# A change to a kernel

A Trainium2 kernel in raw Bass. Each change is traced through the code before it is run; then its result is given, and at the end why.

## The inputs

The reference program's inputs, by name, type and shape:

~~~text
L0_attn_hidden_states: float32 [2, 512, 256]
L0_attn_W_qkvz: float32 [256, 12288]
L0_attn_W_ba: float32 [256, 64]
L0_attn_conv_weight: float32 [8192, 4]
L0_attn_A_log: float32 [32]
L0_attn_dt_bias: float32 [32]
L0_attn_norm_weight: float32 [128]
L0_attn_W_out: float32 [4096, 256]
L0_ffn_positions: int32 [2, 128]
L0_ffn_ln1_w: float32 [256]
L0_ffn_ln2_w: float32 [256]
L0_ffn_q_w: float32 [3072, 256]
L0_ffn_kv_w: float32 [4160, 256]
L0_ffn_o_w: float32 [256, 2048]
L0_ffn_gate_w: float32 [16, 256]
L0_ffn_w1: float32 [16, 352, 256]
L0_ffn_w2: float32 [16, 256, 176]
L0_ffn_sh_gu_w: float32 [704, 256]
L0_ffn_sh_down_w: float32 [256, 352]
~~~

## The kernel

This version passes the check below. Parts that the changes do not touch are left out, as marked.

~~~python
from contextlib import ExitStack
import concourse.bass as bass
from concourse import mybir
P = 128
B, S, H = 2, 512, 256
TOK = B * S
NT = TOK // P
HK = H // P
NK, NV, D = 16, 32, 128
R = NV // NK
CH = 64
TAPS = 4
BL = 32
SB = 16
NC = B * R
STEPS = S // CH
NH = 16
ATT_SCALE = (128 + 64) ** -0.5
E, I, TOPK, SHI = 16, 176, 4, 352
# ... lines 20 to 29 left out
def build(nc, d, out, debug=None):
# ... lines 31 to 34 left out
    with ExitStack() as ctx:
# ... lines 36 to 39 left out
        ps = ctx.enter_context(nc.psum_tensor("ps", [P, 8, 512], F32))
        ident = sb("ident", [P, P])
        total = sb("total", [P, NT, H])
# ... lines 43 to 96 left out
        before = early("before", [P, E, E])
# ... lines 98 to 120 left out
        cw = sb("cw", [P, 4, TAPS])
        normw = sb("normw", [P, 1])
        cv = sb("cv", [P, 4, S])
        kT = sb("kT", [P, 2, TOK])
        qT = sb("qT", [P, TOK])
        vT = sb("vT", [P, 2, S])
        sz = sb("sz", [P, 2, B, R * D])
        junk_x = sb("junk_x", [P, NC, D])
        gh = sb("gh", [P, 2, R, 4, NT])
# ... lines 130 to 137 left out
        nrm = sb("nrm", [P, 2, NT])
        rk2 = sb("rk2", [P, NT])
        rq = sb("rq", [P, 2, NT])
        cb = sb("cb", [P, R, 2, NT])
        qg = sb("qg", [P, 2, R, TOK])
        MTc = sb("MTc", [P, R, NT, BL])
        MTbd = sb("MTbd", [P, R, NT, P])
        T64 = MTbd
        MOFF = sb("MOFF", [P, R, NT, P])
# ... lines 147 to 153 left out
        Tc = sb("Tc", [P, R, NT, BL])
        Xc = MTc
        TTbd = sb("TTbd", [P, R, NT, P])
        BK = sb("BK", [P, R, NT, CH + D])
        AW = sb("AW", [P, 2, R, NT, CH + D])
        vs = sb("vs", [P, 2, R, NT, D])
# ... lines 160 to 162 left out
        xT = sb("xT", [P, 2, R, TOK])
        ss2 = sb("ss2", [P, 2, R, NT])
        rms2 = sb("rms2", [P, R, NT])
        rr2 = sb("rr2", [P, R, NT])
        names = ["s_const", "s_x", "s_stat", "s_sd", "s_rstd", "s_xn", "s_ssq", "s_rms", "s_rrms", "s_xr",
                 "s_tr", "s_trE", "s_ba", "s_baE", "s_g1", "s_g2", "s_g3", "s_dch", "s_g", "s_cum", "s_G", "s_grT",
                 "s_grE", "s_st", "s_eps",
# ... lines 170 to 176 stand in the diff
                 "s_gate", "s_sqx", "s_x2", "s_xE", "s_zero", "s_rezero", "s_wo", "s_wo1", "s_woE",
                 "s_end"]
        sm = {n: sem(n) for n in names}
# ... lines 180 to 186 left out
        def section_end_sync(sp, dmas):
            for s, v in dmas:
                sp.wait_ge(sm[s], v)
            sp.wait_ge(sm["s_end"], 4)
            sp.sem_clear(range(s_first, s_last + 1))
            for who in go:
                sp.sem_inc(go[who], 1)
        def gdn_bodies(eng, body):
            with eng.Fori(0, NK // 2 - 1) as i:
                body(i, 0, False)
# ... lines 197 to 204 stand in the diff
        def _(sp):
            dma = sp.dma_start
            xv = d["x"].rearrange("(t p) h -> p t h", p=P)
            for i in range(2):
                dma(total[:, 4 * i:4 * i + 4, :], xv[:, 4 * i:4 * i + 4, :]).then_inc(sm["s_x"], 16)
# ... lines 210 to 217 left out
            sp.wait_ge(sm["s_grE"], 2)
# ... lines 219 to 222 left out
            sp.wait_ge(sm["s_qk"], 4)
            dma(wqk[:], d["wqk"][1]).then_inc(sm["s_ld"], 16)
            section_end_sync(sp, [("s_ld", 16)])
            with sp.Fori(0, NH) as h:
                sp.wait_ge(sm["s_v"], 2)
                dma(wv[:], d["wv"][1:][bass.ds(h, 1)]).then_inc(sm["s_ld"], 16)
                sp.wait_ge(sm["s_qk"], 4)
                dma(wqk[:], d["wqk"][2:][bass.ds(h, 1)]).then_inc(sm["s_ld"], 16)
                sp.wait_ge(sm["s_o"], 4)
# ... lines 232 to 234 left out
            with sp.Fori(0, NG) as i:
                for j in range(FG):
                    sp.wait_ge(sm["s_gu"], 2 * j + 2)
                    dma(w13[:, j], d["w13"][1:][bass.ds(i, 1), :, j]).then_inc(sm["s_ld"], 16)
                sp.wait_ge(sm["s_dn"], NT)
# ... lines 240 to 244 left out
            for t, n in first:
                dma(t[:], d[n][0] if n in ("wA", "cw", "wz", "wout") else d[n]).then_inc(sm["s_w"], 16)
            def decays_of(h):
                rows = grow_dram.rearrange("(k r) (t c i) -> k c r t i", r=R, c=2, i=CH)
                for c in range(2):
                    src = rows[h, c] if isinstance(h, int) else rows[h, c].squeeze(0)
                    dma(Gbc[c * CH:(c + 1) * CH], src.partition_broadcast(CH)).then_inc(sm["s_gl"], 16)
            def exponentials_of(h):
                rows = erow_dram.rearrange("(k r) n -> k r n", r=R)
                src = rows[h] if isinstance(h, int) else rows[h].squeeze(0)
                dma(Ebc[:], src.partition_broadcast(P)).then_inc(sm["s_gl"], 16)
            decays_of(0)
            exponentials_of(0)
            def blocks_out_and_back():
                for r in range(R):
                    sp.wait_ge(sm["s_mt"], r + 1)
                    dma(mt_dram[r].rearrange("t p i -> p t i"), MTc[:, r]).then_inc(sm["s_mtst"], 16)
                sp.wait_ge(sm["s_mtst"], 16 * R)
# ... lines 263 to 266 left out
                sp.wait_ge(sm["s_solve"], 1)
# ... lines 268 to 271 left out
                sp.wait_ge(sm["s_tbst"], 16 * 2 * R)
                for r in range(R):
                    dma(Tq[:, r], tb_dram[r].rearrange("t q s (i j) -> (q s i) t j", j=SB)).then_inc(sm["s_tq"], 16)
# ... lines 275 to 281 stand in the diff
                    dma(wz[:], d["wz"][slot(1)]).then_inc(sm["s_ld"], 16)
                    sp.wait_ge(sm["s_wo"], NT)
                    dma(wout[:], d["wout"][slot(1)]).then_inc(sm["s_ld"], 16)
            sp.wait_ge(sm["s_gm"], 1)
            decays_of(1)
            sp.wait_ge(sm["s_qg"], R)
            sp.wait_ge(sm["s_pre"], 1)
# ... lines 289 to 292 left out
            def gdn_body(i, par, last):
                if not last:
# ... lines 295 to 297 left out
                    sp.wait_ge(sm["s_qg"], R)
# ... lines 299 to 302 left out
                else:
                    sp.wait_ge(sm["s_wo"], NT)
# ... lines 305 to 308 left out
            dma(out.rearrange("(t p) h -> p t h", p=P), total[:]).then_inc(sm["s_st"], 16)
            sp.wait_ge(sm["s_st"], 16)
        @block.tensor
        def _(pe):
            mm = pe.matmul
# ... lines 314 to 330 left out
            mm(ps[:, 1, 0:NT * NV], cum_mask[:], g_all, start=True, stop=True).then_inc(sm["s_cum"], 1)
# ... lines 332 to 432 left out
            def flow_bank(flow, evacuated):
                if len(flow) >= 2:
                    s, v = flow[-2]
                    pe.wait_ge(sm[s], v)
                flow.append(evacuated)
                return 6 + (len(flow) - 1) % 2
            def transposes(bank, sources, s):
                for i, src in enumerate(sources):
                    last = pe.transpose(ps[:, bank, i * P:(i + 1) * P], src, ident[:])
# ... lines 442 to 448 stand in the diff
                last.then_inc(sm["s_A"], 1)
            def key_products(nx):
                pe.wait_ge(sm["s_silu"], 4)
# ... lines 452 to 457 left out
                last.then_inc(sm["s_kq"], 1)
# ... lines 459 to 464 left out
            def turn_values(flow, u):
                pe.wait_ge(sm["s_silu"], 5 + u)
# ... lines 467 to 476 left out
            def turn_outputs(flow, m):
                pe.wait_ge(sm["s_gate"], 2 * m + 2)
                bank = flow_bank(flow, ("s_xE", m + 1))
                transposes(bank, [xo[:, m % 2, b * R + r, :] for r in range(R) for b in range(B)], "s_x")
            def output_product(par, t):
# ... lines 482 to 488 stand in the diff
                for r in range(R):
                    for sname, v in ready:
                        pe.wait_ge(sm[sname], v(r))
                    for t in range(NT):
# ... lines 493 to 503 stand in the diff
                    r, m = u // 4, u % 4
                    pe.wait_ge(sm["s_pbE"], r + 1)
                    bank = flow_bank(flow, (("s_yE", "s_yF")[u % 2], u // 2 + 1))
                    for i in range(2):
                        last = mm(ps[:, bank, i * (CH + D):(i + 1) * (CH + D)], T64[:, r, 2 * m + i, :],
# ... lines 509 to 512 left out
            for u in range(4):
                project(flow, u)
            key_products(0)
            for n in range(2):
# ... lines 517 to 531 stand in the diff
            def gdn_body(i, par, last_body):
                nx = 1 - par
                flow = []
                def pre(f, *a):
                    if not last_body:
                        f(*a)
# ... lines 538 to 548 left out
                def new_state(n, b):
                    if n:
                        pe.wait_ge(sm["s_R"], 2 * (n - 1) + b + 1)
# ... lines 552 to 556 left out
                def chunk_output(n, b):
                    m, rows, at = n // 2, slice((n % 2) * CH, (n % 2 + 1) * CH), b * S + n * CH
                    if n == STEPS - 1:
                        pe.wait_ge(sm["s_R"], 2 * (n - 1) + b + 1)
# ... lines 561 to 568 left out
                def beside_residuals(n):
# ... lines 570 to 574 left out
                    if n == 2:
                        pre(key_products, nx)
                    if n == 3:
# ... lines 578 to 585 stand in the diff
                    if n == 7:
                        turn_outputs(flow, 2)
                        gate_product(flow, 3)
                def beside_states(n):
# ... lines 590 to 592 left out
                    if n == 2:
                        for k in range(2):
                            pre(turn_queries, flow, k)
                        for k in range(2):
                            pre(turn_keys, flow, nx, k)
# ... lines 598 to 608 stand in the diff
                            key_state(n, b)
                    beside_residuals(n)
                    if n < STEPS - 1:
                        for b in range(B):
                            new_state(n, b)
# ... lines 614 to 630 stand in the diff
            for t in range(NT):
                output_product(0, t)
            section_end(pe, "pe")
        @block.scalar
        def _(act):
            fn = act.activation
            act.wait_ge(sm["s_eps"], 2)
            act.wait_ge(sm["s_stat"], 1)
            fn(sd[:], mv[:, :, 1], ACT.Sqrt, bias=eps5[:]).then_inc(sm["s_sd"], 1)
            for t in range(NT):
# ... lines 641 to 643 left out
                fn(junk[:], xn[:, t, :], ACT.Square, accum_out=ssq[:, t:t + 1]).then_inc(sm["s_ssq"], 1)
            act.wait_ge(sm["s_ssq"], NT)
            fn(rms[:], ssq[:], ACT.Sqrt, bias=eps6[:], scale=1.0 / H).then_inc(sm["s_rms"], 1)
            for i in range(4):
                act.wait_ge(sm["s_tr"], i + 1)
                fn(xnT[:, i // 2, (i % 2) * 512:(i % 2 + 1) * 512], ps[:, i, :], ACT.Copy).then_inc(sm["s_trE"], 1)
            act.wait_ge(sm["s_g1"], 2)
            fn(gb[:], gb[:], ACT.Exp, scale=-1.0).then_inc(sm["s_g2"], 1)
            fn(gs[:], ba[:, :, 0:NV], ACT.Exp, scale=-1.0).then_inc(sm["s_g2"], 1)
            fn(alog[:], alog[:], ACT.Exp).then_inc(sm["s_g2"], 1)
            act.wait_ge(sm["s_g2"], 3)
            fn(gb[:], gb[:], ACT.Ln, bias=1.0).then_inc(sm["s_g3"], 1)
            act.wait_ge(sm["s_G"], 2)
            fn(ga[:], G[:], ACT.Exp).then_inc(sm["s_g2"], 1)
            fn(gc[:], gc[:], ACT.Exp).then_inc(sm["s_g2"], 1)
            act.wait_ge(sm["s_grT"], 2)
            fn(growT[:], ps[0:NV, 3:5, :].rearrange("p a n -> p (a n)"), ACT.Copy).then_inc(sm["s_grE"], 1)
            fn(erowT[:], ps[0:NV, 3:5, :].rearrange("p a n -> p (a n)"), ACT.Exp).then_inc(sm["s_grE"], 1)
            section_end(act, "act")
            def take_qk():
                for j in range(4):
                    act.wait_ge(sm["s_qk"], j + 1)
                    dst = (aqT, akT)[j // 2]
                    fn(dst[:, (j % 2) * 512:(j % 2 + 1) * 512], ps[:, 6 + j % 2, :], ACT.Copy).then_inc(sm["s_qkE"], 1)
            take_qk()
            section_end(act, "act")
            with act.Fori(0, NH) as h:
                for b in range(B):
                    act.wait_ge(sm["s_bias"], b + 1)
                    for qt in range(4):
                        u = 4 * b + qt
                        fn(prob[:, u, 0:(qt + 1) * P], score(b, qt), ACT.Exp, bias=bias[:, u:u + 1],
                           scale=ATT_SCALE, accum_out=psums[:, u:u + 1]).then_inc(sm["s_exp"], 1)
                    if b == 0:
                        take_qk()
                for b in range(B):
                    for kt in range(4):
                        act.wait_ge(sm["s_pT"], 4 * b + kt + 1)
                        fn(probT[:, 4 * b + kt, kt * P:S], ps[:, 3 * b + kt % 3, kt * P:S], ACT.Copy).then_inc(sm["s_pTE"], 1)
                for b in range(B):
                    act.wait_ge(sm["s_pv"], b + 1)
                    fn(attT[:, b * S:(b + 1) * S], ps[:, 6 + b, :], ACT.Copy).then_inc(sm["s_pvE"], 1)
                section_end(act, "act")
            for t in range(NT):
                if t:
                    act.wait_ge(sm["s_ssq"], t)
                fn(junk[:], hid[:, t, :], ACT.Square, accum_out=ssq[:, t:t + 1]).then_inc(sm["s_ssq"], 1)
            act.wait_ge(sm["s_ssq"], NT)
            fn(rms[:], ssq[:], ACT.Sqrt, bias=eps6[:], scale=1.0 / H).then_inc(sm["s_rms"], 1)
            for i in range(4):
                act.wait_ge(sm["s_tr"], i + 1)
                k, n = i // 2, i % 2
                fn(xrT[:, k, n * 512:(n + 1) * 512], ps[:, i, :], ACT.Copy, scale=ln2[:, k:k + 1]).then_inc(sm["s_trE"], 1)
            act.wait_ge(sm["s_g1"], 1)
            fn(lg[:], lg[:], ACT.Exp).then_inc(sm["s_g2"], 1)
            section_end(act, "act")
            with act.Fori(0, NG) as i:
                for u in range(2 * FG):
# ... lines 702 to 704 left out
                    fn(sg[:, u % 2, :], ps[:, 3 * (u % 2), :], ACT.Silu).then_inc(sm["s_sg"], 1)
                section_end(act, "act")
            def tap(u, bank):
                i = (1, 0, 2, 3)[u // 2]
                act.wait_ge(sm["s_A"], u + 1)
# ... lines 710 to 721 stand in the diff
                fn(dec[:], dec[:], ACT.Exp).then_inc(sm["s_E"], 1)
            def query_squares(n, bank):
                act.wait_ge(sm["s_qt"], n + 1)
                for t in range(4 * n, 4 * n + 4):
# ... lines 726 to 731 stand in the diff
                fn(nrm[:], ss[:], ACT.Sqrt, bias=eps6[:]).then_inc(sm["s_nrm"], 1)
            def output_rms(par):
                fn(rms2[:], ss2[:, 1 - par], ACT.Sqrt, bias=eps6[:], scale=1.0 / D).then_inc(sm["s_nrm"], 1)
            def gate_silu(m, bank):
# ... lines 736 to 738 left out
                fn(sz[:, m % 2].rearrange("p b d -> p (b d)"), ps[:, bank, :], ACT.Silu).then_inc(sm["s_zE"], 1)
# ... lines 740 to 747 left out
            def outputs_turned(par, m, bank):
                act.wait_ge(sm["s_x"], m + 1)
                dst = xT[:, par].rearrange("p r (b n) -> p (r b) n", b=B)[:, :, m * P:(m + 1) * P]
                fn(dst, ps[:, bank, :].rearrange("p (a n) -> p a n", a=NC), ACT.Copy, scale=normw[:]).then_inc(sm["s_xE"], 1)
            def take_x(r, src, dst):
                act.wait_ge(sm[src], r + 1)
                fn(Xc[:, r], ps[:, 4 + r, 0:256].rearrange("p (t c) -> p t c", c=BL), ACT.Copy).then_inc(sm[dst], 1)
            def last_blocks(r):
                act.wait_ge(sm["s_pb"], r + 1)
                act.wait_ge(sm["s_t64"], r + 1)
                for q in (1, 3):
                    last = fn(T64[q * BL:(q + 1) * BL, r, :, (q - 1) * BL:q * BL],
                              ps[q * BL:(q + 1) * BL, 4 + r, 256:512].rearrange("p (t c) -> p t c", c=BL), ACT.Copy)
                last.then_inc(sm["s_pbE"], 1)
            def take_products(u, nx):
                r, m = u // 4, u % 4
                act.wait_ge(sm["s_y"], u + 1)
                fn(AW[:, nx, r, 2 * m:2 * m + 2, :],
# ... lines 766 to 773 stand in the diff
                for u in range(0, 8, 2):
                    take_products(u, nx)
            def bank_in(order, x):
                return {"p0": 4, "p1": 5}[x] if x in ("p0", "p1") else 6 + order.index(x) % 2
            order = flow_order(True, False)
            act.wait_ge(sm["s_w"], 16 * 10)
            decays()
            for u in range(4):
                tap(u, bank_in(order, "p%d" % u))
                silu(u, 0)
# ... lines 784 to 797 stand in the diff
                nx = 1 - par
                order = flow_order(not last_body)
                def bank(x):
                    return bank_in(order, x)
                def taps(*units):
                    for u in units:
                        if not last_body:
                            tap(u, bank("p%d" % u))
                def silus(*units):
# ... lines 807 to 812 stand in the diff
                silus(3)
                if not last_body:
                    query_squares(0, bank("q0"))
# ... lines 816 to 843 stand in the diff
            section_end(act, "act")
        @block.vector
        def _(dve):
            tt, ts, stt = dve.tensor_tensor, dve.tensor_scalar, dve.scalar_tensor_tensor
            steps = [0]
            def step(ins):
                steps[0] += 1
                ins.then_inc(sm["s_dch"], 1)
                dve.wait_ge(sm["s_dch"], steps[0])
# ... lines 853 to 863 left out
            for t in range(NT):
                ts(xn[:, t, :], total[:, t, :], mv[:, t, 0:1], rstd[:, t:t + 1], ALU.subtract,
                   ALU.mult).then_inc(sm["s_xn"], 1)
            dve.wait_ge(sm["s_rms"], 1)
            step(dve.reciprocal(rrms[:], rms[:]))
            for t in range(NT):
                ts(xr[:, t, :], xn[:, t, :], rrms[:, t:t + 1], None, ALU.mult).then_inc(sm["s_xr"], 1)
            dve.wait_ge(sm["s_const"], 16 * 11)
            for i in range(4):
                dve.wait_ge(sm["s_tr"], 5 + i)
                k, n = i // 2, i % 2
                ts(xrT[:, k, n * 512:(n + 1) * 512], ps[:, 4 + i, :], ln1[:, k:k + 1], None,
                   ALU.mult).then_inc(sm["s_trE"], 1)
# ... lines 877 to 880 left out
            tt(gb[:], ga[:], gc[:], ALU.max).then_inc(sm["s_g1"], 1)
# ... lines 882 to 887 left out
            stt(g[:], ga[:], -1.0, alog[:].unsqueeze(1).broadcast_to([P, NT, NV]), ALU.mult,
                ALU.mult).then_inc(sm["s_g"], 1)
# ... lines 890 to 973 left out
            with dve.Fori(0, NG) as i:
                for u in range(2 * FG):
# ... lines 976 to 979 left out
                    tt(su[:, n, :], ps[:, 3 * n + 1, :], sg[:, n, :], ALU.mult).then_inc(sm["s_su"], 1)
                    dve.wait_ge(sm["s_su"], u + 1)
                    tt(act_t[:, j, n * 512:(n + 1) * 512], ps[:, 3 * n + 2, :], su[:, n, :],
                       ALU.mult).then_inc(sm["s_act"], 1)
                for t in range(NT):
                    dve.wait_ge(sm["s_dn"], t + 1)
                    tt(total[:, t, :], ps[:, 6 + t % 2, 0:H], total[:, t, :], ALU.add).then_inc(sm["s_dnE"], 1)
                end()
            def convolve(u, bank):
                i = (1, 0, 2, 3)[u // 2]
                for k in range(1, TAPS):
                    if k == 1:
                        dve.wait_ge(sm["s_tap"], u + 1)
                    else:
                        dve.wait_ge(sm["s_taps"], 2 * u + k - 1)
# ... lines 995 to 1000 stand in the diff
                    last = tt(dec[:, r], dec[:, r], gh[:, nx, r, 0, :].unsqueeze(2).broadcast_to([P, NT, CH]), ALU.subtract)
                last.then_inc(sm["s_gsub"], 1)
                dve.tensor_copy(eglast[:, nx], Ebc[:].rearrange("p r (a i) -> p r a i", i=CH)[:, :, :, CH - 1])\
                    .then_inc(sm["s_pre"], 1)
            kq = ps[:, 4:6, :].rearrange("p a (t m i) -> p (a t) m i", m=2, i=CH)
            def key_lengths(nx):
                dve.wait_ge(sm["s_kq"], 1)
                step(tt(diag_k[:], kq[:, :, 0, :], eye_c[:].unsqueeze(1).broadcast_to([P, NT, CH]), ALU.mult))
                dve.tensor_reduce(ss[:, 0, :], diag_k[:], AX.X, ALU.add).then_inc(sm["s_ssk"], 1)
# ... lines 1010 to 1016 stand in the diff
                    rows, w = slice(q * BL, (q + 1) * BL), (q % 2) * BL
                    last = stt(MTc[rows, r], kq[rows, :, 0, w:w + BL], -1.0, dec[rows, r, :, w:w + BL], ALU.mult, ALU.mult)
                last.then_inc(sm["s_mt"], 1)
            def beside_and_attention(r):
                for q in (0, 2):
                    rows = slice(q * BL, (q + 1) * BL)
# ... lines 1023 to 1043 stand in the diff
                    dve.wait_ge(sm["s_blk"], 16 * 4)
                step(tt(Tprod[:, 0:i, 0:i], Tb[:, 0:i, 0:i].rearrange("p j c -> p c j"),
                        blk[:, 0:i, i].unsqueeze(1).broadcast_to([P, i, i]), ALU.mult))
                last = dve.tensor_reduce(Tb[:, i, 0:i], Tprod[:, 0:i, 0:i], AX.X, ALU.add)
# ... lines 1048 to 1056 left out
            def solved_blocks(r):
                dve.wait_ge(sm["s_tq"], 32)
                step(tt(Tc[:, r].rearrange("p t (w j) -> p t w j", w=2), Tq[:, r].unsqueeze(2).broadcast_to([P, NT, 2, SB]),
                        half[:].unsqueeze(1).unsqueeze(3).broadcast_to([P, NT, 2, SB]), ALU.mult))
                transposed_blocks(r, "s_tt")
            def blocks_of_32(r):
                dve.wait_ge(sm["s_pa"], r + 1)
                dve.copy_predicated(Tc[:, r].rearrange("p t c -> p (t c)"), m16[:], ps[:, 4 + r, 256:512])\
                    .then_inc(sm["s_paE"], 1)
                dve.wait_ge(sm["s_paE"], r + 1)
# ... lines 1067 to 1070 left out
            def take_products(u, nx):
                r, m = u // 4, u % 4
                dve.wait_ge(sm["s_y"], u + 1)
                dve.tensor_copy(AW[:, nx, r, 2 * m:2 * m + 2, :],
                                ps[:, 6 + u % 2, 0:2 * (CH + D)].rearrange("p (t d) -> p t d", t=2)).then_inc(sm["s_yF"], 1)
            def output_scale(v):
                dve.wait_ge(sm["s_nrm"], v)
                step(dve.reciprocal(rr2[:], rms2[:]))
            def add_output(t):
                dve.wait_ge(sm["s_wo"], t + 1)
# ... lines 1081 to 1087 stand in the diff
            dve.wait_ge(sm["s_zero"], 3)
            step(dve.tensor_copy(gh[:, 0].rearrange("p r c t -> p (r c t)"), all_gates[:, 0, :]))
            decay_exponents(0)
            order = flow_order(True, False)
            def bank_in(order, x):
                return {"p0": 4, "p1": 5}[x] if x in ("p0", "p1") else 6 + order.index(x) % 2
            for u in range(4):
                convolve(u, bank_in(order, "p%d" % u))
            key_lengths(0)
# ... lines 1097 to 1114 stand in the diff
            dve.wait_ge(sm["s_gl"], 16 * 6)
            decay_exponents(1, 2)
            for r in range(R):
                solved_blocks(r)
# ... lines 1119 to 1123 left out
            def gdn_body(i, par, last_body):
                nx = 1 - par
                order = flow_order(not last_body)
                def bank(x):
                    return bank_in(order, x)
                def residuals(n, b):
# ... lines 1130 to 1134 left out
                    last.then_inc(sm["s_R"], 1)
# ... lines 1136 to 1159 left out
                def pre(f, *a):
                    if not last_body:
                        f(*a)
                def conv(*units):
                    for u in units:
                        if not last_body:
                            convolve(u, bank("p%d" % u))
                def solve_rows(a, b):
                    for k in range(a, b):
                        pre(solve_row, k)
                for n in range(STEPS):
# ... lines 1171 to 1173 left out
                    if n == 0:
                        conv(0)
                    if n == 1:
                        conv(3)
                    if n and n % 2 == 0:
                        gate(n // 2 - 1)
# ... lines 1180 to 1188 stand in the diff
                    if n == 0:
                        conv(1, 2)
                    if n == 2:
# ... lines 1192 to 1217 stand in the diff
                    dve.wait_ge(sm["s_gl"], 48)
                    dve.wait_ge(sm["s_R"], 2 * (STEPS - 1))
# ... lines 1220 to 1231 stand in the diff
            gdn_bodies(dve, gdn_body)
            output_scale(1)
            for t in range(NT):
                add_output(t)
            end()
        @block.gpsimd
        def _(pool):
# ... lines 1239 to 1249 left out
            tt = pool.tensor_tensor
            def mask_decays():
                for r in range(R):
                    last = tt(dec[:, r], Gbc[:, r], e_neg[:].unsqueeze(1).broadcast_to([P, NT, CH]), ALU.add)
                last.then_inc(sm["s_gm"], 1)
            def prepare(nx):
                pool.wait_ge(sm["s_silu"], 4)
                for r in range(R):
                    tt(qg[:, nx, r], qT[:], Ebc[:, r], ALU.mult).then_inc(sm["s_qg"], 1)
                pool.wait_ge(sm["s_qg"], R)
                for i, q in enumerate((1, 3)):
                    pool.memset(MTbd[q * BL:(q + 1) * BL, :, :, (q - 1) * BL:q * BL], 0.0).then_inc(sm["s_rezero"], 1)
                    pool.wait_ge(sm["s_rezero"], i + 1)
                for r in range(R):
                    pool.wait_ge(sm["s_mt"], r + 1)
                    for q in range(4):
                        rows = slice(q * BL, (q + 1) * BL)
                        if r or q:
                            pool.wait_ge(sm["s_bd"], 4 * r + q)
                        pool.tensor_copy(MTbd[rows, r, :, q * BL:(q + 1) * BL], MTc[rows, r]).then_inc(sm["s_bd"], 1)
                pool.wait_ge(sm["s_bd"], 4 * R)
            pool.wait_ge(sm["s_w"], 16 * 10)
            pool.wait_ge(sm["s_gl"], 16 * 3)
            mask_decays()
            for x in (MTbd, MOFF, TTbd):
                pool.memset(x[:], 0.0).then_inc(sm["s_zero"], 1)
            for x in (xT[:, 1], ss2[:, 1]):
# ... lines 1277 to 1279 left out
            pool.wait_ge(sm["s_gl"], 16 * 6)
# ... lines 1281 to 1283 left out
            def gdn_body(i, par, last_body):
                if not last_body:
                    prepare(1 - par)
                    pool.wait_ge(sm["s_gl"], 48)
# ... lines 1288 to 1333 left out
def constants():
# ... lines 1335 to 1342 left out
    row, col = i[:, None] % BL, np.arange(BL)[None]
# ... lines 1344 to 1355 left out
        "before": np.tile((e[None] < e[:, None]).astype(np.float32), (P, 1, 1)),
# ... lines 1357 to 1371 left out
~~~

## The check

Each version is built for the chip and then run in the instruction-level simulator with its race detector on. The run must end, and the outputs must be finite and agree with the reference within bounds. A version can fail by a data race, a semaphore race, a deadlock, NaN or inf, wrong values, a read of memory that it has not written, or a refusal by the build. The simulator fills memory that was never written with NaN and refuses most reads of bytes that still belong to an earlier tile.

## Change 1, to the kernel above

~~~diff
--- before.py
+++ after.py
@@ -170,7 +170,7 @@
                  "s_w", "s_qk", "s_qkE", "s_v", "s_vE", "s_sc", "s_msk", "s_max", "s_bias", "s_exp", "s_rec",
                  "s_prob", "s_pT", "s_pTE", "s_pv", "s_pvE", "s_o", "s_oE", "s_ld",
                  "s_gu", "s_sg", "s_su", "s_act", "s_dn", "s_dnE",
-                 "s_A", "s_tap", "s_taps", "s_conv", "s_silu", "s_gm", "s_gsub", "s_E", "s_gl", "s_pre", "s_kq", "s_ssk",
+                 "s_A", "s_raw", "s_vconv", "s_vtaps", "s_cb", "s_ovs", "s_tap", "s_taps", "s_conv", "s_silu", "s_gm", "s_gsub", "s_E", "s_gl", "s_pre", "s_kq", "s_ssk",
                  "s_kt", "s_kd", "s_qt", "s_sqq", "s_vt", "s_vTE", "s_nrm", "s_rr", "s_mt", "s_mtst", "s_blk", "s_solve",
                  "s_tbst", "s_tq", "s_at", "s_bd", "s_z", "s_zE", "s_qg", "s_tt", "s_xa", "s_xaE", "s_pa", "s_paE",
                  "s_tt2", "s_t64", "s_xb", "s_xbE", "s_pb", "s_pbE", "s_y", "s_yE", "s_yF", "s_p1", "s_R", "s_p2", "s_S", "s_O",
@@ -197,8 +197,10 @@
                 body(i, 1, False)
             body(NK // 2 - 1, 0, False)
             body(NK // 2 - 1, 1, True)
+        def output_bank(t):
+            return t % 2 + (4 if t < 4 else 0)
         def flow_order(prepares, scans=True):
-            order = ("p2 p3 z0 q0 q1 k0 k1 x0 p4 p5 z1 p6 v0 v1 p7 x1 z2 v2 v3 x2 z3 x3 y0 y1 y2 y3 y4 y5 y6 y7").split()
+            order = ("p2 p3 z0 q0 q1 k0 k1 x0 p4 p5 z1 x1 z2 x2 z3 v0 v1 p6 p7 x3 v2 v3 y0 y1 y2 y3 y4 y5 y6 y7").split()
             return [x for x in order if (scans if x[0] in "zx" else prepares)]
         block = ctx.enter_context(nc.Block())
         @block.sync
@@ -275,7 +277,8 @@
             def ahead(slot, new_z):
                 sp.wait_ge(sm["s_A"], 8)
                 dma(wA[:], d["wA"][slot(2)]).then_inc(sm["s_ld"], 16)
-                sp.wait_ge(sm["s_conv"], 8)
+                sp.wait_ge(sm["s_conv"], 4)
+                sp.wait_ge(sm["s_vconv"], 4)
                 dma(cw[:], d["cw"][slot(2)]).then_inc(sm["s_ld"], 16)
                 if new_z:
                     sp.wait_ge(sm["s_z"], 4)
@@ -442,7 +445,7 @@
                 last.then_inc(sm[s], 1)
             def project(flow, u):
                 i, b = (1, 0, 2, 3)[u // 2], u % 2
-                bank = 4 + u if u < 2 else flow_bank(flow, ("s_conv", u + 1))
+                bank = 4 + u if u < 2 else flow_bank(flow, ("s_conv", u + 1) if u < 4 else ("s_raw", u - 3))
                 for k in range(HK):
                     last = mm(ps[:, bank, :], wA[:, k, i * P:(i + 1) * P], xnT[:, k, b * S:(b + 1) * S],
                               start=(k == 0), stop=(k == HK - 1))
@@ -482,7 +485,7 @@
                 if t >= 2:
                     pe.wait_ge(sm["s_woE"], t - 1)
                 for r in range(R):
-                    last = mm(ps[:, 4 + t % 2, r * H:(r + 1) * H], xT[:, 1 - par, r, t * P:(t + 1) * P],
+                    last = mm(ps[:, output_bank(t), r * H:(r + 1) * H], xT[:, 1 - par, r, t * P:(t + 1) * P],
                               wout[:, r, :], start=True, stop=True)
                 last.then_inc(sm["s_wo"], 1)
             def level(lhs, rhs, at, s, ready):
@@ -493,11 +496,13 @@
                         last = mm(ps[:, 4 + r, at + t * BL:at + (t + 1) * BL], lhs[:, r, t, :], rhs[:, r, t, :],
                                   start=True, stop=True)
                     last.then_inc(sm[s], 1)
+            def first_products():
+                level(MTbd, Tc, 0, "s_xa", [("s_bd", lambda r: 4 * R), ("s_tt", lambda r: r + 1)])
             def blocks_of_32():
-                level(MTbd, Tc, 0, "s_xa", [("s_bd", lambda r: 4 * R), ("s_tt", lambda r: r + 1)])
                 level(TTbd, Xc, 256, "s_pa", [("s_xaE", lambda r: r + 1)])
+            def beside_products():
+                level(MOFF, Tc, 0, "s_xb", [("s_paE", lambda r: r + 1)])
             def chunks_from_32():
-                level(MOFF, Tc, 0, "s_xb", [("s_paE", lambda r: r + 1)])
                 level(TTbd, Xc, 256, "s_pb", [("s_xbE", lambda r: r + 1), ("s_tt2", lambda r: r + 1)])
             def solve_products(flow):
                 for u in range(R * NT // 2):
@@ -517,15 +522,18 @@
                 turn_queries(flow, n)
             for n in range(2):
                 turn_keys(flow, 0, n)
-            for u in (4, 5, 6):
+            for u in (4, 5):
                 project(flow, u)
             for u in (0, 1):
                 turn_values(flow, u)
-            project(flow, 7)
+            for u in (6, 7):
+                project(flow, u)
             for u in (2, 3):
                 turn_values(flow, u)
             pe.wait_ge(sm["s_at"], R)
+            first_products()
             blocks_of_32()
+            beside_products()
             chunks_from_32()
             solve_products(flow)
             section_end(pe, "pe")
@@ -578,8 +586,6 @@
                         turn_outputs(flow, 0)
                     if n == 4:
                         gate_product(flow, 1)
-                    if n == 5:
-                        pre(turn_values, flow, 1)
                     if n == 6:
                         turn_outputs(flow, 1)
                         gate_product(flow, 2)
@@ -598,11 +604,6 @@
                     if n == 3:
                         for u in (4, 5):
                             pre(project, flow, u)
-                    if n == 4:
-                        pre(project, flow, 6)
-                        pre(turn_values, flow, 0)
-                    if n == 5:
-                        pre(project, flow, 7)
                 for n in range(STEPS):
                     if n:
                         for b in range(B):
@@ -614,17 +615,26 @@
                     beside_states(n)
                     for b in range(B):
                         chunk_output(n, b)
-                    if n == 6:
+                    if n == 5:
                         for t in range(4):
                             output_product(par, t)
-                        for u in (2, 3):
-                            pre(turn_values, flow, u)
-                        for t in range(4, 8):
-                            output_product(par, t)
+                pe.wait_ge(sm["s_woE"], 4)
+                pre(first_products)
+                pe.wait_ge(sm["s_R"], 2 * (STEPS - 1))
+                for t in (4, 5):
+                    output_product(par, t)
+                pre(blocks_of_32)
+                for u in (0, 1):
+                    pre(turn_values, flow, u)
+                for u in (6, 7):
+                    pre(project, flow, u)
                 turn_outputs(flow, 3)
-                pe.wait_ge(sm["s_woE"], NT)
-                pre(blocks_of_32)
+                pre(beside_products)
+                for t in (6, 7):
+                    output_product(par, t)
                 pre(chunks_from_32)
+                for u in (2, 3):
+                    pre(turn_values, flow, u)
                 pre(solve_products, flow)
                 section_end(pe, "pe")
             gdn_bodies(pe, gdn_body)
@@ -710,12 +720,17 @@
                 if u >= 4:
                     act.wait_ge(sm["s_silu"], u - 3)
                 fn(cv[:, u % 4, :], ps[:, bank, :], ACT.Copy, scale=cw[:, i, TAPS - 1:TAPS]).then_inc(sm["s_tap"], 1)
+                if u >= 4:
+                    if u >= 6:
+                        act.wait_ge(sm["s_vt"], u - 5)
+                    fn(vT[:, u % 2, :], ps[:, bank, :], ACT.Copy).then_inc(sm["s_raw"], 1)
             def silu(u, nx):
                 b = u % 2
                 dst = (kT[:, nx, b * S:(b + 1) * S], qT[:, b * S:(b + 1) * S], vT[:, b, :], vT[:, b, :])[u // 2]
-                act.wait_ge(sm["s_conv"], u + 1)
-                if u >= 6:
-                    act.wait_ge(sm["s_vt"], u - 5)
+                if u < 4:
+                    act.wait_ge(sm["s_conv"], u + 1)
+                else:
+                    act.wait_ge(sm["s_vconv"], u - 3)
                 fn(dst, cv[:, u % 4, :], ACT.Silu).then_inc(sm["s_silu"], 1)
             def decays():
                 act.wait_ge(sm["s_gsub"], 1)
@@ -726,6 +741,21 @@
                     q = ps[:, bank, (t % 4) * P:(t % 4 + 1) * P]
                     last = fn(q, q, ACT.Square, accum_out=ss[:, 1, t:t + 1])
                 last.then_inc(sm["s_sqq"], 1)
+            def decayed_keys(n, nx, bank):
+                act.wait_ge(sm["s_kt"], n + 1)
+                if n == 0:
+                    act.wait_ge(sm["s_cb"], 1)
+                for t in range(4 * n, 4 * n + 4):
+                    for r in range(R):
+                        last = fn(BK[:, r, t, CH:], ps[:, bank, (t % 4) * P:(t % 4 + 1) * P], ACT.Copy,
+                                  scale=cb[:, r, 1, t:t + 1])
+                last.then_inc(sm["s_kd"], 1)
+            def values(u, nx, bank):
+                r, n = u // 2, u % 2
+                act.wait_ge(sm["s_vt"], u + 1)
+                for t in range(4 * n, 4 * n + 4):
+                    last = fn(vs[:, nx, r, t, :], ps[:, bank, (t % 4) * P:(t % 4 + 1) * P], ACT.Copy, scale=nrm[:, 0, t:t + 1])
+                last.then_inc(sm["s_vTE"], 1)
             def norms():
                 act.wait_ge(sm["s_ssk"], 1)
                 act.wait_ge(sm["s_sqq"], 2)
@@ -766,8 +796,6 @@
                    ps[:, 6 + u % 2, 0:2 * (CH + D)].rearrange("p (t d) -> p t d", t=2), ACT.Copy).then_inc(sm["s_yE"], 1)
             def solved(nx):
                 for r in range(R):
-                    take_x(r, "s_xa", "s_xaE")
-                for r in range(R):
                     take_x(r, "s_xb", "s_xbE")
                 for r in range(R):
                     last_blocks(r)
@@ -784,14 +812,25 @@
             for n in range(2):
                 query_squares(n, bank_in(order, "q%d" % n))
             norms()
+            for n in range(2):
+                decayed_keys(n, 0, bank_in(order, "k%d" % n))
+            act.wait_ge(sm["s_nrm"], 1)
             for u in (4, 5):
                 tap(u, bank_in(order, "p%d" % u))
-                silu(u, 0)
+            silu(4, 0)
+            silu(5, 0)
+            for u in (0, 1):
+                values(u, 0, bank_in(order, "v%d" % u))
             for u in (6, 7):
                 tap(u, bank_in(order, "p%d" % u))
-                silu(u, 0)
+            silu(6, 0)
+            silu(7, 0)
+            for u in (2, 3):
+                values(u, 0, bank_in(order, "v%d" % u))
             act.wait_ge(sm["s_gsub"], 2)
             fn(dec[:], dec[:], ACT.Exp)
+            for r in range(R):
+                take_x(r, "s_xa", "s_xaE")
             solved(0)
             section_end(act, "act")
             def gdn_body(i, par, last_body):
@@ -807,6 +846,10 @@
                     for u in units:
                         if not last_body:
                             silu(u, nx)
+                def vals(*units):
+                    for u in units:
+                        if not last_body:
+                            values(u, nx, bank("v%d" % u))
                 taps(0, 1, 2, 3)
                 silus(0, 1, 2)
                 gate_silu(0, bank("z0"))
@@ -816,28 +859,40 @@
                     query_squares(1, bank("q1"))
                     norms()
                 output_rms(par)
+                for k in range(2):
+                    if not last_body:
+                        decayed_keys(k, nx, bank("k%d" % k))
                 output_squares(par, 0)
                 outputs_turned(par, 0, bank("x0"))
                 taps(4, 5)
-                silus(4)
                 gate_silu(1, bank("z1"))
-                silus(5)
-                taps(6)
-                silus(6)
-                taps(7)
                 output_squares(par, 1)
                 outputs_turned(par, 1, bank("x1"))
-                silus(7)
                 gate_silu(2, bank("z2"))
                 output_squares(par, 2)
                 outputs_turned(par, 2, bank("x2"))
                 gate_silu(3, bank("z3"))
                 if not last_body:
+                    for r in range(R):
+                        take_x(r, "s_xa", "s_xaE")
+                silus(4, 5)
+                vals(0, 1)
+                taps(6, 7)
+                if not last_body:
                     decays()
                 output_squares(par, 3)
                 outputs_turned(par, 3, bank("x3"))
                 if not last_body:
-                    solved(nx)
+                    for r in range(R):
+                        take_x(r, "s_xb", "s_xbE")
+                silus(6, 7)
+                if not last_body:
+                    for r in range(R):
+                        last_blocks(r)
+                vals(2, 3)
+                if not last_body:
+                    for u in range(0, 8, 2):
+                        take_products(u, nx)
                 section_end(act, "act")
             gdn_bodies(act, gdn_body)
             output_rms(0)
@@ -995,6 +1050,16 @@
                     row = cv[:, u % 4, k:S]
                     stt(row, ps[:, bank, 0:S - k], cw[:, i, TAPS - 1 - k:TAPS - k], row, ALU.mult, ALU.add)\
                         .then_inc(sm["s_conv" if k == TAPS - 1 else "s_taps"], 1)
+            def convolve_values(u):
+                for k in range(1, TAPS):
+                    if k == 1:
+                        dve.wait_ge(sm["s_tap"], u + 1)
+                        dve.wait_ge(sm["s_raw"], u - 3)
+                    else:
+                        dve.wait_ge(sm["s_vtaps"], 2 * (u - 4) + k - 1)
+                    row = cv[:, u % 4, k:S]
+                    stt(row, vT[:, u % 2, 0:S - k], cw[:, u // 2, TAPS - 1 - k:TAPS - k], row,
+                        ALU.mult, ALU.add).then_inc(sm["s_vconv" if k == TAPS - 1 else "s_vtaps"], 1)
             def decay_exponents(nx, k=1):
                 dve.wait_ge(sm["s_gm"], k)
                 for r in range(R):
@@ -1010,7 +1075,8 @@
                 dve.wait_ge(sm["s_ssk"], 1)
                 step(ts(rk2[:], ss[:, 0, :], 1e-6, None, ALU.add))
                 step(dve.reciprocal(rk2[:], rk2[:]))
-                step(tt(cb[:], gh[:, nx, :, 2:4, :], rk2[:].unsqueeze(1).unsqueeze(1).broadcast_to([P, R, 2, NT]), ALU.mult))
+                tt(cb[:], gh[:, nx, :, 2:4, :], rk2[:].unsqueeze(1).unsqueeze(1).broadcast_to([P, R, 2, NT]), ALU.mult).then_inc(sm["s_cb"], 1)
+                dve.wait_ge(sm["s_cb"], 1)
             def system(r):
                 step(tt(dec[:, r], dec[:, r], cb[:, r, 0, :].unsqueeze(2).broadcast_to([P, NT, CH]), ALU.mult))
                 for q in range(4):
@@ -1023,21 +1089,10 @@
                     stt(MOFF[rows, r, :, (q + 1) * BL:(q + 2) * BL], kq[rows, :, 0, BL:2 * BL], -1.0,
                         dec[rows, r, :, BL:2 * BL], ALU.mult, ALU.mult)
                 tt(BK[:, r, :, 0:CH], kq[:, :, 1, :], dec[:, r], ALU.mult).then_inc(sm["s_at"], 1)
-            def decayed_keys(n, bank):
-                dve.wait_ge(sm["s_kt"], n + 1)
-                for r in range(R):
-                    last = tt(BK[:, r, 4 * n:4 * n + 4, CH:], ps[:, bank, :].rearrange("p (t d) -> p t d", d=D),
-                              cb[:, r, 1, 4 * n:4 * n + 4].unsqueeze(2).broadcast_to([P, 4, D]), ALU.mult)
-                last.then_inc(sm["s_kd"], 1)
             def query_scale(nx):
                 dve.wait_ge(sm["s_nrm"], 1)
                 step(dve.reciprocal(rq[:, nx], nrm[:, 1, :]))
                 step(ts(rq[:, nx], rq[:, nx], D ** -0.5, None, ALU.mult))
-            def values(u, nx, bank):
-                r, n = u // 2, u % 2
-                dve.wait_ge(sm["s_vt"], u + 1)
-                tt(vs[:, nx, r, 4 * n:4 * n + 4, :], ps[:, bank, :].rearrange("p (t d) -> p t d", d=D),
-                   nrm[:, 0, 4 * n:4 * n + 4].unsqueeze(2).broadcast_to([P, 4, D]), ALU.mult).then_inc(sm["s_vTE"], 1)
             def solve_row(i):
                 if i == 1:
                     step(dve.tensor_copy(Tb[:], eye16[:]))
@@ -1081,7 +1136,7 @@
                 for r in range(R):
                     if r:
                         dve.wait_ge(sm["s_wo1"], t + 1)
-                    stt(total[:, t, :], ps[:, 4 + t % 2, r * H:(r + 1) * H], rr2[:, r, t:t + 1], total[:, t, :],
+                    stt(total[:, t, :], ps[:, output_bank(t), r * H:(r + 1) * H], rr2[:, r, t:t + 1], total[:, t, :],
                         ALU.mult, ALU.add).then_inc(sm["s_woE" if r else "s_wo1"], 1)
             all_gates = gates[:].rearrange("p (k r) c t -> p k (r c t)", r=R)
             dve.wait_ge(sm["s_w"], 16 * 10)
@@ -1097,18 +1152,11 @@
             dve.wait_ge(sm["s_E"], 1)
             for r in range(R):
                 system(r)
-            for n in range(2):
-                decayed_keys(n, bank_in(order, "k%d" % n))
             for r in range(R):
                 beside_and_attention(r)
-            for u in (4, 5, 6):
-                convolve(u, bank_in(order, "p%d" % u))
+            for u in range(4, 8):
+                convolve_values(u)
             query_scale(0)
-            for u in (0, 1):
-                values(u, 0, bank_in(order, "v%d" % u))
-            convolve(7, bank_in(order, "p7"))
-            for u in (2, 3):
-                values(u, 0, bank_in(order, "v%d" % u))
             for i in range(1, SB):
                 solve_row(i)
             step(dve.tensor_copy(gh[:, 1].rearrange("p r c t -> p (r c t)"), all_gates[:, 1, :]))
@@ -1180,9 +1228,6 @@
                     if n == 3:
                         for r in range(R):
                             pre(beside_and_attention, r)
-                    if n == 5:
-                        pre(query_scale, nx)
-                        pre(values, 0, nx, bank("v0") if not last_body else 0)
                     if n < STEPS - 1:
                         for b in range(B):
                             states(n, b)
@@ -1192,26 +1237,19 @@
                         pre(key_lengths, nx)
                         for r in range(R):
                             pre(system, r)
-                        for k in range(2):
-                            pre(decayed_keys, k, bank("k%d" % k) if not last_body else 0)
                     if n == 3:
-                        conv(4, 5)
-                        solve_rows(1, 5)
+                        solve_rows(1, 6)
                     if n == 4:
-                        conv(6)
-                        solve_rows(5, 10)
+                        solve_rows(6, 10)
+                        pre(query_scale, nx)
+                        output_scale(1 if last_body else 2)
                     if n == 5:
-                        pre(values, 1, nx, bank("v1") if not last_body else 0)
                         solve_rows(10, SB)
-                        conv(7)
-                    if n == 6:
-                        output_scale(1 if last_body else 2)
                         for t in range(4):
                             add_output(t)
-                        for u in (2, 3):
-                            pre(values, u, nx, bank("v%d" % u) if not last_body else 0)
-                        for t in range(4, NT):
-                            add_output(t)
+                if not last_body:
+                    for r in range(R):
+                        solved_blocks(r)
                 if not last_body:
                     h = 2 * i + par + 2
                     src = all_gates[:, h, :] if isinstance(i, int) else all_gates[:, bass.ds(i * 2 + (par + 2), 1), :].squeeze(1)
@@ -1220,12 +1258,19 @@
                     dve.wait_ge(sm["s_S"], 2 * (STEPS - 1))
                     step(dve.tensor_copy(gh[:, par].rearrange("p r c t -> p (r c t)"), src))
                     decay_exponents(par)
-                    for r in range(R):
-                        solved_blocks(r)
                 gate(3)
+                for u in (4, 5):
+                    pre(convolve_values, u)
+                for t in (4, 5):
+                    add_output(t)
                 if not last_body:
                     for r in range(R):
                         blocks_of_32(r)
+                for u in (6, 7):
+                    pre(convolve_values, u)
+                for t in (6, 7):
+                    add_output(t)
+                if not last_body:
                     for u in range(1, 8, 2):
                         take_products(u, nx)
                 end()
~~~

### Trace

1. Hunks, in order.
 - Names: adds `s_raw`, `s_vconv`, `s_vtaps`, `s_cb`, `s_ovs`.
 - `output_bank`: t 0-3 in banks 4,5, t 4-7 in banks 0,1. `flow_order` is rearranged.
 - SP: `cw` reload waits `s_conv` 4 and `s_vconv` 4.
 - `project`: u>=4 evacuated by `s_raw`.
 - Output product and the level functions: new bank, functions split.
 - PE prologue, body and tail: p6, p7, v0-v3 and outputs 4-7 move after the scan; the `s_woE` NT wait goes.
 - ACT: raw copy into `vT`; `silu` waits `s_vconv`; takes over `decayed_keys` and `values`; body reordered.
 - DVE: `convolve_values` from `vT`; `cb` signalled by `s_cb`; `solved_blocks` moves ahead of the `gh` copy; outputs split 4+2+2.

2. Flow banks. Indices: p2 0, p3 1, z0 2, q0 3, q1 4, k0 5, k1 6, x0 7, p4 8, p5 9, z1 10, x1 11, z2 12, x2 13, z3 14, v0 15, v1 16, p6 17, p7 18, x3 19, v2 20, v3 21, y0 22. PE issue: q,k at n=2, x0 and then p4,p5 at n=3, z1 at n=4, x1,z2 at n=6, x2,z3 at n=7, then v0 v1 p6 p7 x3 v2 v3 y. They agree (z0, p2, p3 are issued in omitted lines). y0 is even, so `6 + u % 2` holds; without scans there are 14 entries before y0, also even. In the last body no p, q, k, v name is looked up, because `vals`, `taps` and the key loop test `last_body`.

3. `vT` and `cv`. Could the raw copy overwrite values still in use? u=4 writes slot 0. DVE waits `s_tap` 5 and `s_raw` 1; its three taps chain through `s_vtaps` 1, 2 (for u=7: 7, 8). `silu(4)` overwrites slot 0 only after `s_vconv` 1, PE transposes after `s_silu` 5, and raw u=6 waits `s_vt` 1 (u=7: 2). `cv` slot u%4 was last read by `silu(u-4)`, covered by `s_silu` u-3. `cw[:, u // 2]` gives 2,2,3,3, the same as `(1, 0, 2, 3)[u // 2]`.

4. Evacuation by `s_raw`. The bank is read by the tap copy and then by the raw copy, on one engine; the Trainium skill's PSUM page calls ScalarE's queue strict FIFO, and the increment sits on the second reader. DVE no longer reads that bank for u>=4. `cw` reload: `s_vconv` 4 implies all eight taps, ACT's use included.

5. `decayed_keys` on ACT. `cb` comes from DVE through `s_cb` 1, waited at n=0; the second call follows it. The targets `BK[..., CH:]` are disjoint from DVE's `0:CH`. PE later passes the k0,k1 banks under the evacuation semaphore of `turn_keys`, whose line is left out; `s_kd` is still incremented once per n. A `[P,1]` scale on `ACT.Copy` has the form `tap` already uses.

6. `values` reads `nrm[:, 0]`, which ACT itself wrote. The skill's VectorE page measured a same-engine ScalarE accumulator output used as the next scale as stale without a wait. The prologue adds `act.wait_ge(sm["s_nrm"], 1)`; the body adds none. Is the body unordered? DVE's `query_scale` at n=4 waits `s_nrm` 1; DVE later runs `convolve_values(4)`, giving `s_vconv` 1; ACT's `silu(4)` waits for that before `values(0)`. The chain closes it. In the prologue `query_scale` follows the convolutions, and there the explicit wait closes it.

7. Banks 4,5. Outputs 0-3 move to n=5. `kq` was last read in `beside_and_attention` at DVE n=3, before `states(3)`; PE's `key_state(4)` needs that state, so the reads are over. `first_products` waits `s_woE` 4 (add_output(3) done) and `s_tt`. Then `s_xaE` guards columns 256:512, `s_paE` guards the MOFF write, and `s_xbE` with `s_tt2` the next one, each per r. `Xc`=`MTc` is rewritten only after `s_xb`, which PE issues after reading it for `s_pa`.

8. Banks 0,1 for outputs 4-7. PE waits `s_R` 14. `new_state(1)` waits `s_R` 1,2, so the first residual counted is n=1 and 14 is n=7, the last. The last state read is covered by `s_S` through `key_state(7)`. The bank numbers of residuals, states and chunk outputs are left out; if chunk outputs lay in 0 or 1, `gate(3)` would collide with `output_product(par, 4)`. No printed line puts them there. Among the new outputs, t=6 waits `s_woE` 5 and t=7 waits 6, which closes their reuse of the banks.

9. Deadlock at the tail: does `gate(3)` wait for `output_squares(3)`, now behind `silus(4, 5)`, which need DVE work after `gate(3)`? In the passing code DVE runs `gate(0)` at n=2 before `key_lengths`, whose `s_ssk` is waited in `norms()`, which precedes `output_squares(par, 0)` on ACT. Such a wait would already have deadlocked there, so `gate(0)` has none, and likely `gate(3)` has none on `output_squares(3)`.

10. SP order. `first_products` needs `s_tq`, and p7 now comes after it; `ahead` waits `s_A` 8. Could `ahead` precede `blocks_out_and_back`? In the passing code p7's bank needed `values(0)`, issued by DVE after `solve_rows(1, 5)`, which needs `s_blk`. So `ahead` must already come after that round trip, and the function runs through to the `s_tq` DMA.

11. Tail walked. DVE: solved_blocks, gh, gate(3), convolve 4,5, add 4,5, blocks_of_32, convolve 6,7, add 6,7, odd products. PE: first products (`s_tt`), outputs 4,5 (`s_woE` 3,4 already met), blocks (`s_xaE` from ACT after z3), v0,v1 (`s_silu` 5,6), p6,p7 (`s_vTE` 1,2), x3 (`s_gate` 8), beside products (`s_paE`), outputs 6,7 (`s_woE` 5,6), chunks, v2,v3, y. ACT: take_x, silus 4,5, vals, taps 6,7, decays, x3, take_x xb, silus 6,7 (`s_vconv` 3,4), last_blocks, vals 2,3, even products. Every wait points to something earlier in its own or another queue.
 - n=5: PE stops at t=2 for `s_woE` 1. DVE gets there after solve rows, which need only SP; `new_state(5)` was already issued.
 - `output_scale` at n=4 waits `s_nrm` 2 (1 in the last body); ACT's norms and output rms need only n=2 work.

12. Prologue. ACT's `values(0)` and `values(1)` come between taps 5 and 6, and PE turns v0,v1 before p6. DVE's `convolve_values(6)` waits for tap 6, whose chain needs only `s_vconv` 1,2. `take_x` for `s_xa` moves out of `solved` but still precedes it. No cycle.

13. The removed `s_woE` NT wait. Its job in banks 4,5 passes to the `s_woE` 4 wait. Increments 7,8 now have no waiter in the body, but DVE issues them before `end()`, and the final add_output loop already ends in that form. `s_ovs` is never used; an unused name orders nothing.

14. Weighing. No printed line yields a race, a cycle or a stale read. The riskiest new access is ACT's `scale=nrm[:, 0, t:t + 1]` in the body, closed by `query_scale`'s `s_nrm` wait, then `s_vconv`, then `silu`. What remains open is the unprinted scan layout of banks 0,1, where the `s_R` wait fits residuals there. The forecast is that the version passes.

Verdict before the run: it passes the check (chance of passing: 85 in 100).

### Result

The version passed the check.

## Why change 1 passed

A near version was refused by the build:

~~~text
ValueError: I-5150: Engine Pool is invalid for TensorScalarPtr instruction. Must be DVE. A scalar_tensor_tensor runs only on the Vector engine (DVE), and the compiler refuses the program. Use nc.vector.scalar_tensor_tensor
  line 1249, in build: @block.gpsimd
  line 1306, in _: prepare(0)
  line 1286, in prepare: convolve_values(u)
  line 1275, in convolve_values: pool.scalar_tensor_tensor(row, vT[:, u % 2, 0:S - k], cw[:, u // 2, TAPS - 1 - k:TAPS - k], row,
~~~

From that version to this one (the hunks that bear on the fault; 12 others are left out):

~~~diff
--- before.py
+++ after.py
@@ -1036,4 +1051,14 @@
                     stt(row, ps[:, bank, 0:S - k], cw[:, i, TAPS - 1 - k:TAPS - k], row, ALU.mult, ALU.add)\
                         .then_inc(sm["s_conv" if k == TAPS - 1 else "s_taps"], 1)
+            def convolve_values(u):
+                for k in range(1, TAPS):
+                    if k == 1:
+                        dve.wait_ge(sm["s_tap"], u + 1)
+                        dve.wait_ge(sm["s_raw"], u - 3)
+                    else:
+                        dve.wait_ge(sm["s_vtaps"], 2 * (u - 4) + k - 1)
+                    row = cv[:, u % 4, k:S]
+                    stt(row, vT[:, u % 2, 0:S - k], cw[:, u // 2, TAPS - 1 - k:TAPS - k], row,
+                        ALU.mult, ALU.add).then_inc(sm["s_vconv" if k == TAPS - 1 else "s_vtaps"], 1)
             def decay_exponents(nx, k=1):
                 dve.wait_ge(sm["s_gm"], k)
@@ -1130,4 +1155,6 @@
             for r in range(R):
                 beside_and_attention(r)
+            for u in range(4, 8):
+                convolve_values(u)
             query_scale(0)
             for i in range(1, SB):
@@ -1236,7 +1260,16 @@
                     decay_exponents(par)
                 gate(3)
+                for u in (4, 5):
+                    pre(convolve_values, u)
+                for t in (4, 5):
+                    add_output(t)
                 if not last_body:
                     for r in range(R):
                         blocks_of_32(r)
+                for u in (6, 7):
+                    pre(convolve_values, u)
+                for t in (6, 7):
+                    add_output(t)
+                if not last_body:
                     for u in range(1, 8, 2):
                         take_products(u, nx)
@@ -1265,14 +1298,4 @@
                     last = tt(dec[:, r], Gbc[:, r], e_neg[:].unsqueeze(1).broadcast_to([P, NT, CH]), ALU.add)
                 last.then_inc(sm["s_gm"], 1)
-            def convolve_values(u):
-                for k in range(1, TAPS):
-                    if k == 1:
-                        pool.wait_ge(sm["s_tap"], u + 1)
-                        pool.wait_ge(sm["s_raw"], u - 3)
-                    else:
-                        pool.wait_ge(sm["s_vtaps"], 2 * (u - 4) + k - 1)
-                    row = cv[:, u % 4, k:S]
-                    pool.scalar_tensor_tensor(row, vT[:, u % 2, 0:S - k], cw[:, u // 2, TAPS - 1 - k:TAPS - k], row,
-                                              ALU.mult, ALU.add).then_inc(sm["s_vconv" if k == TAPS - 1 else "s_vtaps"], 1)
             def prepare(nx):
                 pool.wait_ge(sm["s_silu"], 4)
@@ -1283,7 +1306,4 @@
                     pool.memset(MTbd[q * BL:(q + 1) * BL, :, :, (q - 1) * BL:q * BL], 0.0).then_inc(sm["s_rezero"], 1)
                     pool.wait_ge(sm["s_rezero"], i + 1)
-                for u in (4, 5):
-                    convolve_values(u)
-                pool.wait_ge(sm["s_vconv"], 2)
                 for r in range(R):
                     pool.wait_ge(sm["s_mt"], r + 1)
@@ -1294,6 +1314,4 @@
                         pool.tensor_copy(MTbd[rows, r, :, q * BL:(q + 1) * BL], MTc[rows, r]).then_inc(sm["s_bd"], 1)
                 pool.wait_ge(sm["s_bd"], 4 * R)
-                for u in (6, 7):
-                    convolve_values(u)
             pool.wait_ge(sm["s_w"], 16 * 10)
             pool.wait_ge(sm["s_gl"], 16 * 3)
~~~

The version holds at the engine choice for the new three-operand step. `convolve_values` issues `stt(row, vT[:, u % 2, 0:S - k], cw[:, u // 2, TAPS - 1 - k:TAPS - k], row, ALU.mult, ALU.add)` in the vector block, where `stt` is bound by `tt, ts, stt = dve.tensor_tensor, dve.tensor_scalar, dve.scalar_tensor_tensor`.

The near version had the same operands in the gpsimd block as `pool.scalar_tensor_tensor`, called from `prepare`. The build stopped there: "Engine Pool is invalid for TensorScalarPtr instruction. Must be DVE". That rule comes from the message. `vT`, `cv` and `cw` are all SBUF, so Pool's lack of PSUM access was not the obstacle. How the rest of the near version would have behaved is not run.

Moving the work to DVE makes its queue order matter. In the body `convolve_values(4)` and `(5)` follow `gate(3)`, and 6 and 7 follow `blocks_of_32`. ACT and PE are reordered to match: `silus(4, 5)`, `vals(0, 1)`, `taps(6, 7)`, and `project` of 6 and 7 after `turn_values` of 0 and 1. Within a body, the waits on `s_conv`, `s_tap`, `s_raw`, `s_vtaps`, `s_vconv`, `s_silu` and `s_vt` order the reuse of `cv` and `vT`. That these waits suffice comes from the code and the pass.

The trace in hindsight. The forecast was right. Steps 3, 4 and 11 decided it: slot reuse in `vT` and `cv`, bank release through `s_raw`, and the acyclic tail. One gap: step 3 traced the convolution's data but never asked whether its engine may issue it, which is what broke the near version; here the `stt` binding answers it. Steps 5, 7, 8 and 10 rested partly on left-out lines (`turn_keys`' evacuation semaphore, the waits in `key_state`, the scan's bank numbers, the placing of the `s_blk` DMA). The result settles step 8's doubt about banks 0 and 1 and step 9's about `gate(3)` for the simulator; the chip is not run.

To carry over. When elementwise work is moved between engines, first check that the instruction is one the target engine accepts (the build takes `scalar_tensor_tensor` on DVE and refuses it on Pool); then retrace every queue that waits on the moved work.
